# A change to a kernel

A Trainium2 kernel in raw Bass. Each change is traced through the code before it is run; then its result is given, and at the end why.

## The inputs

From the reference program:

~~~python
kernel_name = 'mk_sandwich_d1_jaxref_r4_ce00f2'
~~~

The reference program's inputs, by name, type and shape:

~~~text
L0_attn_x: float32 [8, 1024, 256]
L0_attn_norm_w: float32 [256]
L0_attn_in_proj_w: float32 [3080, 256]
L0_attn_conv_w: float32 [2560, 4]
L0_attn_conv_b: float32 [2560]
L0_attn_dt_bias: float32 [8]
L0_attn_A_log: float32 [8]
L0_attn_D_skip: float32 [8]
L0_attn_gnorm_w: float32 [512]
L0_attn_out_proj_w: float32 [256, 512]
L0_ffn_W_up: float32 [1024, 256]
L0_ffn_W_down: float32 [256, 1024]
L0_ffn_W_q: float32 [512, 256]
L0_ffn_keys: float32 [4, 64, 2, 64]
L0_ffn_down_embed: float32 [1024, 256]
L0_ffn_up_embed: float32 [1024, 256]
~~~

## The kernel

This version passes the check below. Parts that the changes do not touch are left out, as marked.

~~~python
from contextlib import ExitStack
import concourse.bass as bass
from concourse import mybir
P = 128
ALU = mybir.AluOpType
ACT = mybir.ActivationFunctionType
BF16 = mybir.dt.bfloat16
F32 = mybir.dt.float32
U32 = mybir.dt.uint32
AX_X = mybir.AxisListType.X
D = 256
DK = D // P
# ... lines 13 to 15 left out
INNER = HEADS * HD
# ... lines 17 to 20 left out
CH = 2
TOK = CH * CHUNK
# ... lines 23 to 25 left out
FF = 1024
FT = FF // P
# ... lines 28 to 39 left out
    def __init__(self, sem, per=1):
        self.sem, self.per = sem, per
    def at(self, group, k=0):
        return group * self.per + k + 1
def later(group):
    return not (isinstance(group, int) and group == 0)
# ... lines 46 to 53 left out
def sandwich(nc, x, in_wT, norm_w, conv_w, conv_b, dt_bias, A_log, D_skip, gnorm_w, out_wT,
             upT, downT, wq, keysT, down_eT, up_e, out):
    NG = x.shape[0] // TOK
# ... lines 57 to 59 left out
    with ExitStack() as ctx:
# ... lines 61 to 67 left out
        w_out = sb("w_out", [P, INNER // P, D])
        w_up = sb("w_up", [P, DK, FF])
        w_down = sb("w_down", [P, FT, D])
        w_de = sb("w_de", [P, DK, EXPERTS])
        w_ue = sb("w_ue", [P, ET, D])
# ... lines 73 to 85 left out
        keep_tab = sb("keep_tab", [P, 2, NG])
        half_neg = sb("half_neg", [P, 2 * CH])
        x_in = sb("x_in", [P, CH, D])
        x_res = sb("x_res", [P, CH, D])
        u = sb("u", [P, CH, D])
        hn = sb("hn", [P, CH, D])
# ... lines 92 to 126 left out
        rsy = sb("rsy", [P, CH])
# ... lines 128 to 138 left out
        yv = sb("yv", [P, CH, INNER])
        ssq = sb("ssq", [P, CH])
        yT = sb("yT", [P, INNER])
        v = sb("v", [P, CH, D])
        x1 = sb("x1", [P, CH, D])
        x1_late = sb("x1_late", [P, CH, D])
        h2T = sb("h2T", [P, DK, TOK])
        hid = sb("hid", [P, FT, TOK])
# ... lines 147 to 165 left out
        f = sb("f", [P, CH, D])
# ... lines 167 to 170 left out
        banks = [ctx.enter_context(nc.psum_tensor(f"bank{i}", [P, 512], F32)) for i in range(6)]
        ring, pairb, yb, f0 = banks[0:2], banks[2:4], banks[4], banks[5]
# ... lines 173 to 184 left out
        hn_done, hT_ps, hT_sb = sig("hn_done"), sig("hT_ps"), sig("hT_sb")
        dt_ps, dt_sb, dt_abs, dte_done, da_done = (sig(n) for n in ("dt_ps", "dt_sb", "dt_abs", "dte_done", "da_done"))
        cum_ps, cum_sb, cum_diff, ecum_done = (sig(n) for n in ("cum_ps", "cum_sb", "cum_diff", "ecum_done"))
# ... lines 188 to 191 left out
        X_ps, X_sb, z_ps, z_done = sig("X_ps", CH), sig("X_sb", CH), sig("z_ps", CH), sig("z_done", CH)
        Bt_ps, Bt_sb = sig("Bt_ps", 2 * CH), sig("Bt_sb", 2 * CH)
        sc_ps, sL_done = sig("sc_ps", 2 * CH), sig("sL_done", 2 * CH)
        Yi_ps, Yi_read = sig("Yi_ps", CH), sig("Yi_read", CH)
        Xdt_done, Xw_done, DX_done = sig("Xdt_done", CH), sig("Xw_done", CH), sig("DX_done", CH)
        S_ps, H_scaled, H_done, H_kept = sig("S_ps", CH), sig("H_scaled", CH), sig("H_done", CH), sig("H_kept")
        bounds_done = sig("bounds_done")
        Yn_ps, Yn_read = sig("Yn_ps", CH), sig("Yn_read", CH)
        y_done, sq_done = sig("y_done", CH), sig("sq_done", CH)
        yT_ps, yT_sb = sig("yT_ps", CH), sig("yT_sb", CH)
        rooty, out_ps, out_read = sig("rooty"), sig("out_ps", CH), sig("out_read")
# ... lines 203 to 206 left out
        up_ps, up_done = sig("up_ps", FT // 2), sig("up_done", FT // 2)
# ... lines 208 to 222 left out
        def _(sp):
# ... lines 224 to 232 left out
            sp.dma_start(xbcT[0:64, 0:2, :], keysT).then_inc(loaded_c, 16)
            sp.dma_start(w_in[:], in_wT).then_inc(loaded_in, 16)
            sp.dma_start(w_out[:], out_wT).then_inc(loaded_out, 16)
            sp.dma_start(w_up[:], upT).then_inc(loaded_w, 16)
            sp.dma_start(w_de[:], down_eT).then_inc(loaded_w, 16)
            sp.dma_start(w_down[:], downT).then_inc(loaded_w, 16)
            sp.dma_start(w_ue[:], up_e).then_inc(loaded_w, 16)
            def rows_of(g, more):
                if later(g):
                    sp.wait_ge(xres_read.sem, xres_read.at(g - 1))
                sp.dma_start(x_res[:], xv[g]).then_inc(xres_loaded, 16)
                if more:
                    sp.wait_ge(x_read.sem, x_read.at(g))
                    sp.dma_start(x_in[:], xv[g + 1]).then_inc(x_loaded, 16)
            def store(e):
                sp.wait_ge(o_done.sem, o_done.at(e))
# ... lines 249 to 259 stand in the diff
        @block.gpsimd
        def _(pool):
            own = Steps()
            nc.gpsimd.memset(tri[:], 1.0).then_inc(own_pool, own.one())
            nc.gpsimd.memset(ones[:], 1.0).then_inc(own_pool, own.one())
            nc.gpsimd.memset(ident[:], 0.0).then_inc(own_pool, own.one())
            nc.gpsimd.memset(mask_b[:], 0.0).then_inc(own_pool, own.one())
            nc.gpsimd.memset(zero_b[:], 0.0).then_inc(own_pool, own.one())
            nc.gpsimd.memset(halo[:], 0.0).then_inc(own_pool, own.one())
            nc.gpsimd.memset(H[:], 0.0).then_inc(own_pool, own.one())
            nc.gpsimd.memset(minus1[:], -1.0).then_inc(own_pool, own.one())
            nc.gpsimd.memset(half_neg[:], -0.5).then_inc(own_pool, own.one())
            nc.gpsimd.memset(keep_tab[:, 0], FLT_MAX).then_inc(own_pool, own.one())
            nc.gpsimd.memset(keep_tab[:, 1], -FLT_MAX).then_inc(own_pool, own.one())
            pool.wait_ge(own_pool, own.n)
            nc.gpsimd.memset(keep_tab[:, :, 0:NG:SEQ], 0.0).then_inc(own_pool, own.one())
# ... lines 276 to 289 left out
            def mixer_norm(g):
                pool.wait_ge(stats1.sem, stats1.at(g))
                pool.sem_inc(arrived_pool, 1)
                nc.gpsimd.tensor_scalar(ve[:, 0:CH], mv1[:, :, 1], EPS, None, ALU.add).then_inc(own_pool, own.one())
                nc.gpsimd.tensor_scalar(ve[:, CH:], mv1[:, :, 1], 1.0 + EPS, EPS * EPS, ALU.mult, ALU.add)\
                    .then_inc(own_pool, own.one())
                pool.wait_ge(own_pool, own.n)
                if later(g):
                    pool.wait_ge(hn_done.sem, hn_done.at(g - 1))
                    pool.wait_ge(u_done.sem, u_done.at(g - 1))
                nc.gpsimd.tensor_tensor(rs12[:], ve[:], half_neg[:], ALU.pow).then_inc(own_pool, own.one())
                pool.sem_inc(arrived_pool, 1)
                nc.gpsimd.tensor_scalar(neg_mean[:], mv1[:, :, 0], -1.0, None, ALU.mult).then_inc(own_pool, own.one())
                pool.wait_ge(own_pool, own.n)
                nc.gpsimd.tensor_tensor(shift12[:].rearrange("p (n c) -> p n c", n=2),
                                        rs12[:].rearrange("p (n c) -> p n c", n=2), bc(neg_mean[:], 1, 2), ALU.mult)\
                    .then_inc(root1.sem, 1)
            def mixer_halo(g):
                pool.wait_ge(halo_kept.sem, halo_kept.at(g))
                if later(g):
                    pool.wait_ge(conv_done.sem, conv_done.at(g - 1, TILES - 1))
                nc.gpsimd.tensor_tensor(halo_sum[:], halo[:], cw[:, :, 0:1].to_broadcast([P, TILES, TAPS - 1]), ALU.mult)\
                    .then_inc(own_pool, own.one())
                nc.gpsimd.tensor_tensor(halo_part[:], halo[:, :, 1:], cw[:, :, 1:2].to_broadcast([P, TILES, TAPS - 2]),
                                        ALU.mult).then_inc(own_pool, own.one())
                pool.wait_ge(own_pool, own.n)
                nc.gpsimd.tensor_tensor(halo_sum[:, :, 0:2], halo_sum[:, :, 0:2], halo_part[:], ALU.add)\
                    .then_inc(own_pool, own.one())
                pool.wait_ge(own_pool, own.n)
                nc.gpsimd.tensor_tensor(halo_part[:, :, 0:1], halo[:, :, 2:3], cw[:, :, 2:3], ALU.mult)\
                    .then_inc(own_pool, own.one())
                pool.wait_ge(own_pool, own.n)
                nc.gpsimd.tensor_tensor(halo_sum[:, :, 0:1], halo_sum[:, :, 0:1], halo_part[:, :, 0:1], ALU.add)\
                    .then_inc(halo_summed.sem, 1)
# ... lines 324 to 360 left out
            def mixer_cum(g):
                pool.wait_ge(cum_sb.sem, cum_sb.at(g))
# ... lines 363 to 368 left out
            def mixer_keep(g):
                pool.wait_ge(bounds_done.sem, bounds_done.at(g))
                if later(g):
                    pool.wait_ge(H_done.sem, H_done.at(g - 1, CH - 1))
# ... lines 373 to 389 left out
            def mixer_decay(g, c):
                if c == 0:
                    pool.wait_ge(H_kept.sem, H_kept.at(g))
                else:
                    pool.wait_ge(H_done.sem, H_done.at(g, c - 1))
# ... lines 395 to 405 left out
            def mixer_root_y(g):
# ... lines 407 to 411 left out
                nc.gpsimd.tensor_tensor(rsy[:], vey[:], half_neg[:, 0:CH], ALU.pow).then_inc(rooty.sem, 1)
# ... lines 413 to 451 left out
                        pool.wait_ge(cls_done.sem, cls_done.at(e, c))
                        pool.wait_ge(W_part.sem, W_part.at(e, c * (RH - 1) + RH - 2))
                        nc.gpsimd.tensor_tensor(W[:, EXPERTS - 1:], W[:, EXPERTS - 1:], clsum[:, c:c + 1], ALU.add)\
                            .then_inc(W_done.sem, 1)
            def do_group(g, e, f, n):
                a, b, c = g is not None, e is not None, f is not None
                if a:
                    mixer_dt_abs(g)
                if b:
                    tail_root4(e)
                if c:
                    collect(f, 0, 2, 3)
                if a:
                    mixer_dt(g)
                    mixer_keep(g)
                if c:
# ... lines 468 to 475 stand in the diff
                    mixer_decay(g, 0)
                if c:
                    tail_root(f, statsf, mvf, vf, rsf, rootf)
                if a:
                    mixer_scale(g, 1)
                    mixer_skip(g, 1)
                    mixer_decay(g, 1)
                if b:
# ... lines 484 to 497 stand in the diff
                pool.sem_clear(own_pool)
                own.restart()
            mixer_norm(0)
            mixer_halo(0)
            do_group(0, None, None, 1)
            do_group(1, 0, None, 2)
            do_group(2, 1, 0, 3)
            with pool.Fori(3, NG - 1) as g:
                do_group(g, g - 1, g - 2, g + 1)
            do_group(NG - 1, NG - 2, NG - 3, None)
            do_group(None, NG - 1, NG - 2, None)
            do_group(None, None, NG - 1, None)
        @block.scalar
        def _(act):
            own = Steps()
            act.wait_ge(loaded_c, 16 * 9)
# ... lines 514 to 516 left out
            for k in range(DK):
                act.wait_ge(simw_ps, k + 1)
                nc.scalar.activation(w_sim[:, k, :], ring[k][:, :], ACT.Copy).then_inc(own_act, own.one())
# ... lines 520 to 524 left out
            def mixer_norm(g, t):
                act.wait_ge(root1.sem, root1.at(g))
                if t is not None:
                    act.wait_ge(h2T_ps.sem, h2T_ps.at(t))
                elif later(g):
                    act.wait_ge(hT_ps.sem, hT_ps.at(g - 1))
                for c in range(CH):
                    last = nc.scalar.activation(hn[:, c, :], x_in[:, c, :], ACT.Identity,
                                                scale=rs12[:, CH + c:CH + c + 1], bias=shift12[:, CH + c:CH + c + 1])
                last.then_inc(hn_done.sem, 1)
            def mixer_u(g):
                act.wait_ge(root1.sem, root1.at(g))
                if later(g):
                    act.wait_ge(out_read.sem, out_read.at(g - 1))
                for c in range(CH):
                    last = nc.scalar.activation(u[:, c, :], x_in[:, c, :], ACT.Identity,
                                                scale=rs12[:, c:c + 1], bias=shift12[:, c:c + 1])
                last.then_inc(u_done.sem, 1)
                act.wait_ge(u_done.sem, u_done.at(g))
# ... lines 544 to 549 stand in the diff
                act.wait_ge(dt_ps.sem, dt_ps.at(g))
                if later(g):
                    act.wait_ge(da_done.sem, da_done.at(g - 1))
                nc.scalar.activation(dtp[:], yb[:, 0:CH * HEADS].rearrange("p (c h) -> p c h", c=CH), ACT.Copy)\
                    .then_inc(dt_sb.sem, 1)
            def mixer_dt_exp(g):
                act.wait_ge(dt_abs.sem, dt_abs.at(g))
                nc.scalar.activation(dte[:], dt1[:], ACT.Exp, scale=-1.0).then_inc(dte_done.sem, 1)
            def silu(g, j):
                act.wait_ge(conv_done.sem, conv_done.at(g, 2 * j + 1))
                nc.scalar.activation(xbcT[:, 2 * j:2 * j + 2, :], acc[:, j % 2], ACT.Silu)\
                    .then_inc(silu_done.sem, 1)
            def mixer_pair(g, j):
                r = j % 2
                ps = ring[j % 2]
                act.wait_ge(pair_ps.sem, pair_ps.at(g, j))
                if j == 0:
                    act.wait_ge(halo_summed.sem, halo_summed.at(g))
                nc.scalar.activation(halo[:, 2 * j:2 * j + 2, :],
                                     ps[:].rearrange("p (a t) -> p a t", a=2)[:, :, TOK - TAPS + 1:], ACT.Copy)\
# ... lines 570 to 577 left out
            def mixer_cum(g):
# ... lines 579 to 581 left out
                nc.scalar.activation(cum[:, 0:3:2],
                                     yb[:, 0:2 * CH * HEADS].rearrange("p (a c h) -> p a c h", a=2, c=CH), ACT.Copy)\
                    .then_inc(cum_sb.sem, 1)
            def mixer_exp(g):
                act.wait_ge(cum_diff.sem, cum_diff.at(g))
                if later(g):
                    act.wait_ge(H_done.sem, H_done.at(g - 1, CH - 1))
                nc.scalar.activation(ecum[:], cum[:], ACT.Exp).then_inc(ecum_done.sem, 1)
            def mixer_decay(g, c):
                for q in range(2):
                    act.wait_ge(rows_ps.sem, rows_ps.at(g, 2 * c + q))
                    k = 2 * c + q
                    if k >= 2 or later(g):
                        act.wait_ge(sL_done.sem, sL_done.at(g, k - 2))
                    for i in range(4):
                        h = 4 * q + i
                        last = nc.scalar.activation(Ldec[:, h, :], pairb[q][:, i * P:(i + 1) * P], ACT.Exp,
                                                    bias=ncum[:, c, h:h + 1])
                    last.then_inc(decay_done.sem, 1)
            def mixer_move(g, c):
# ... lines 602 to 606 left out
                nc.scalar.activation(Xt[:], ring[c][:], ACT.Copy).then_inc(X_sb.sem, 1)
            def mixer_B(g, c):
                for q in range(2):
                    act.wait_ge(Bt_ps.sem, Bt_ps.at(g, 2 * c + q))
                    if c or later(g):
                        act.wait_ge(S_ps.sem, S_ps.at(g, c - 1))
                    nc.scalar.activation(Btok[:, 4 * q:4 * q + 4, :],
                                         pairb[q][:].rearrange("p (h t) -> p h t", h=4), ACT.Copy)\
                        .then_inc(Bt_sb.sem, 1)
            def mixer_z(g, c):
                act.wait_ge(z_ps.sem, z_ps.at(g, c))
                if later(g):
                    act.wait_ge(sq_done.sem, sq_done.at(g - 1, c))
                nc.scalar.activation(zs[:, c], ring[c][:], ACT.Silu).then_inc(z_done.sem, 1)
            def mixer_square(g, c):
                act.wait_ge(y_done.sem, y_done.at(g, c))
                if c == 0 and later(g):
                    act.wait_ge(rooty.sem, rooty.at(g - 1))
                nc.scalar.activation(zs[:, c], yv[:, c], ACT.Square, accum_out=ssq[:, c:c + 1])\
                    .then_inc(sq_done.sem, 1)
            def mixer_yT(g, c):
# ... lines 628 to 634 stand in the diff
                for c in range(CH):
                    last = nc.scalar.activation(hn[:, c, :], x1[:, c, :], ACT.Identity, scale=rs4[:, c:c + 1],
                                                bias=shift4[:, c:c + 1])
                last.then_inc(h2_done.sem, 1)
            def tail_keep(t):
                act.wait_ge(xres_read.sem, xres_read.at(t))
                if later(t):
                    act.wait_ge(o_done.sem, o_done.at(t - 1))
                nc.scalar.activation(x1_late[:], x1[:], ACT.Copy).then_inc(x1_kept.sem, 1)
            def tail_h2T(t):
                act.wait_ge(h2T_ps.sem, h2T_ps.at(t))
                if later(t):
                    act.wait_ge(A_ps.sem, A_ps.at(t - 1, CH - 1))
                nc.scalar.activation(h2T[:], yb[:].rearrange("p (k t) -> p k t", k=DK), ACT.Copy)\
                    .then_inc(h2T_sb.sem, 1)
            def ffn_sim(e, c):
                act.wait_ge(sim_ps.sem, sim_ps.at(e, c))
                if later(e):
                    act.wait_ge(earg_done.sem, earg_done.at(e - 1))
                nc.scalar.activation(sim[:, c].rearrange("p a h k -> p (a h k)"), yb[:], ACT.Copy)\
                    .then_inc(sim_sb.sem, 1)
            def ffn_up(e, j):
# ... lines 657 to 659 left out
                nc.scalar.activation(hid[:, 2 * j:2 * j + 2, :], yb[:].rearrange("p (a t) -> p a t", a=2), ACT.Silu)\
                    .then_inc(up_done.sem, 1)
# ... lines 662 to 677 left out
            def ffn_WT(e, c):
                for q in range(2):
# ... lines 680 to 682 left out
                    elif later(e):
                        act.wait_ge(f_ps.sem, f_ps.at(e - 1))
                    nc.scalar.activation(WT[:, 4 * q:4 * q + 4, :],
                                         pairb[q][:].rearrange("p (h t) -> p h t", h=4), ACT.Copy)\
                        .then_inc(WT_sb.sem, 1)
            def ffn_out(e):
# ... lines 689 to 691 left out
                nc.scalar.activation(f[:], f0[:].rearrange("p (c d) -> p c d", c=CH), ACT.Copy).then_inc(f_sb.sem, 1)
            def do_group(g, e, f, n):
                a, b, c = g is not None, e is not None, f is not None
# ... lines 695 to 731 left out
                    ffn_experts(f, 1, 3)
                if b:
                    ffn_up(e, 1)
                pairs(7)
                if b:
                    ffn_exp(e)
                if a:
                    mixer_cum(g)
                pairs(8)
                if b:
                    ffn_up(e, 2)
                pairs(9)
                if b:
                    ffn_up(e, 3)
                if a:
                    silu(g, PAIRS - 2)
                    silu(g, PAIRS - 1)
# ... lines 749 to 757 stand in the diff
                    mixer_B(g, 0)
                if a:
                    mixer_move(g, 1)
                    mixer_decay(g, 1)
                    mixer_square(g, 0)
                    mixer_B(g, 1)
                if b:
                    tail_keep(e)
                    ffn_experts(e, 0, 0, 1)
                if a:
                    mixer_yT(g, 0)
                    mixer_square(g, 1)
                    mixer_yT(g, 1)
# ... lines 771 to 778 stand in the diff
            mixer_norm(0, None)
            mixer_hT(0)
            mixer_u(0)
            do_group(0, None, None, 1)
            do_group(1, 0, None, 2)
            do_group(2, 1, 0, 3)
            with act.Fori(3, NG - 1) as g:
                do_group(g, g - 1, g - 2, g + 1)
            do_group(NG - 1, NG - 2, NG - 3, None)
            do_group(None, NG - 1, NG - 2, None)
            do_group(None, None, NG - 1, None)
        @block.vector
        def _(dve):
            own = Steps()
            V = nc.vector
            dve.wait_ge(loaded_c, 16 * 9)
# ... lines 795 to 804 left out
            def mixer_stats(g):
                dve.wait_ge(x_loaded, 16 * (g + 1))
                if later(g):
                    dve.wait_ge(root1.sem, root1.at(g - 1))
                for c in range(CH):
                    V.bn_stats(lnst[:, c, :], x_in[:, c, :]).then_inc(own_dve, own.one())
                dve.wait_ge(own_dve, own.n)
                for c in range(CH):
                    last = V.bn_aggr(mv1[:, c, :], lnst[:, c, :])
                last.then_inc(stats1.sem, 1)
                if later(g):
                    dve.wait_ge(halo_kept.sem, halo_kept.at(g - 1))
                    dve.wait_ge(H_kept.sem, H_kept.at(g - 1))
                V.tensor_copy(keep[:].unsqueeze(2), keep_tab[:, :, bass.ds(g, 1)]).then_inc(bounds_done.sem, 1)
                dve.wait_ge(bounds_done.sem, bounds_done.at(g))
                if later(g):
                    dve.wait_ge(halo_taken.sem, halo_taken.at(g - 1, PAIRS - 1))
                V.tensor_scalar(halo[:], halo[:], keep[:, 0:1], keep[:, 1:2], ALU.min, ALU.max)\
                    .then_inc(halo_kept.sem, 1)
            def mixer_conv(g, j):
                r = j % 2
                ps = ring[r]
# ... lines 827 to 846 left out
            def mixer_scores(g, c):
                for q in range(2):
# ... lines 849 to 852 left out
                    V.tensor_tensor(sL[:, 4 * q:4 * q + 4, :], pairb[q][:].rearrange("p (h t) -> p h t", h=4),
                                    Ldec[:, 4 * q:4 * q + 4, :], ALU.mult).then_inc(sL_done.sem, 1)
            def mixer_state(g, c):
# ... lines 856 to 859 left out
                V.tensor_tensor(heads3(yv[:, c]), heads3(ring[1 - c][:]), bc(ecum[:, 0, c, :], 2, HD), ALU.mult)\
                    .then_inc(Yi_read.sem, 1)
            def mixer_step(g, c):
                dve.wait_ge(H_scaled.sem, H_scaled.at(g, c))
                dve.wait_ge(S_ps.sem, S_ps.at(g, c))
                V.tensor_tensor(H[:], H[:], ring[c][:], ALU.add).then_inc(H_done.sem, 1)
            def mixer_gate(g, c):
                dve.wait_ge(Yi_read.sem, Yi_read.at(g, c))
                dve.wait_ge(Yn_ps.sem, Yn_ps.at(g, c))
                V.tensor_tensor(yv[:, c], yv[:, c], yb[:], ALU.add).then_inc(Yn_read.sem, 1)
                dve.wait_ge(Yn_read.sem, Yn_read.at(g, c))
                dve.wait_ge(z_done.sem, z_done.at(g, c))
                V.tensor_tensor(yv[:, c], yv[:, c], zs[:, c], ALU.mult).then_inc(y_done.sem, 1)
            def tail_sum(t):
                dve.wait_ge(rooty.sem, rooty.at(t))
                dve.wait_ge(u_done.sem, u_done.at(t))
                dve.wait_ge(out_ps.sem, out_ps.at(t, CH - 1))
# ... lines 877 to 883 stand in the diff
                for c in range(CH):
                    V.bn_stats(sumst[:, c, :], v[:, c, :]).then_inc(own_dve, own.one())
                dve.wait_ge(own_dve, own.n)
                for c in range(CH):
                    last = V.bn_aggr(mv2[:, c, :], sumst[:, c, :])
                last.then_inc(stats3.sem, 1)
            def tail_residual(t):
                dve.wait_ge(root3.sem, root3.at(t))
                for c in range(CH):
                    V.tensor_scalar(v[:, c, :], v[:, c, :], mv2[:, c, 0:1], rs3[:, c:c + 1],
                                    ALU.subtract, ALU.mult).then_inc(own_dve, own.one())
                dve.wait_ge(own_dve, own.n)
                dve.wait_ge(xres_loaded, 16 * (t + 1))
                if later(t):
                    dve.wait_ge(x1_kept.sem, x1_kept.at(t - 1))
                    dve.wait_ge(h2_done.sem, h2_done.at(t - 1))
# ... lines 900 to 1004 left out
            def do_group(g, e, f, n):
                a, b, c = g is not None, e is not None, f is not None
# ... lines 1007 to 1009 left out
                            mixer_conv(g, j)
                conv(0)
                if b:
                    tail_residual(e)
                conv(1)
                if c:
                    ffn_last(f, 1)
                    ffn_mask(f, 1, 0)
                conv(2)
                if c:
                    ffn_times(f, 1, 0)
                conv(3)
                if c:
                    for h in range(1, RH):
                        ffn_mask(f, 1, h)
                        ffn_times(f, 1, h)
                conv(4)
# ... lines 1027 to 1032 stand in the diff
                    ffn_stats(f)
                if a:
                    mixer_scores(g, 0)
                    mixer_state(g, 0)
                if b:
                    ffn_last(e, 0)
                    ffn_mask(e, 0, 0)
                if c:
                    ffn_store(f)
                if a:
                    mixer_gate(g, 0)
                    mixer_step(g, 0)
                if b:
                    ffn_times(e, 0, 0)
                    ffn_mask(e, 0, 1)
                if a:
                    mixer_scores(g, 1)
                if b:
                    ffn_times(e, 0, 1)
                if a:
                    mixer_state(g, 1)
                if b:
                    ffn_mask(e, 0, 2)
                if a:
                    mixer_gate(g, 1)
                if b:
# ... lines 1059 to 1066 stand in the diff
                if a:
                    tail_sum(g)
                dve.wait_ge(own_dve, own.n)
                dve.sem_clear(own_dve)
                own.restart()
            mixer_stats(0)
            dve.wait_ge(loaded_out, 16)
            for k in range(INNER // P):
                V.tensor_scalar(w_out[:, k, :], w_out[:, k, :], gw[:, k:k + 1], None, ALU.mult)\
                    .then_inc(own_dve, own.one())
            dve.wait_ge(own_dve, own.n)
            dve.sem_inc(folded, 1)
            do_group(0, None, None, 1)
            do_group(1, 0, None, 2)
            do_group(2, 1, 0, 3)
            with dve.Fori(3, NG - 1) as g:
                do_group(g, g - 1, g - 2, g + 1)
            do_group(NG - 1, NG - 2, NG - 3, None)
            do_group(None, NG - 1, NG - 2, None)
            do_group(None, None, NG - 1, None)
        @block.tensor
        def _(pe):
            mm = nc.tensor.matmul
            pe.wait_ge(consts, 1)
            pe.wait_ge(loaded_c, 16 * 9)
            for k in range(DK):
                for s in range(2 * RH):
                    last = mm(ring[k][:, s * KEYS:(s + 1) * KEYS], hid[0:64, s, k * P:(k + 1) * P],
                              xbcT[0:64, 0:2, :].rearrange("p a (b k) -> p (a b) k", k=KEYS)[:, s, :],
                              start=True, stop=True)
# ... lines 1097 to 1106 stand in the diff
                                                   hn[:, c, k * P:(k + 1) * P], ident[:])
# ... lines 1108 to 1113 stand in the diff
                                  w_in[:, k, INNER + XBC:], start=k == 0, stop=k == DK - 1)
                last.then_inc(dt_ps.sem, 1)
            def mixer_pair(g, j):
# ... lines 1117 to 1126 stand in the diff
                    pe.wait_ge(conv_done.sem, conv_done.at(g, 2 * j - 3))
                for a in range(2):
                    at = INNER + (2 * j + a) * P
                    for k in range(DK):
                        last = mm(ring[j % 2][:, a * TOK:(a + 1) * TOK], w_in[:, k, at:at + P], hT[:, k, :],
                                  start=k == 0, stop=k == DK - 1)
                last.then_inc(pair_ps.sem, 1)
            def mixer_cum(g, e):
                pe.wait_ge(da_done.sem, da_done.at(g))
                if e is not None:
                    pe.wait_ge(up_done.sem, up_done.at(e, 1))
                n = CH * HEADS
                mm(yb[:, 0:n], tri[:], da[:].rearrange("p c h -> p (c h)"), start=True, stop=True)
                mm(yb[:, n:2 * n], ones[:], da[:].rearrange("p c h -> p (c h)"), start=True, stop=True)\
                    .then_inc(cum_ps.sem, 1)
            def mixer_z(g, c):
                pe.wait_ge(conv_done.sem, conv_done.at(g, 2 * (2 + c) + 1))
                for k in range(DK):
                    last = mm(ring[c][:], hT[:, k, c * P:(c + 1) * P], w_in[:, k, 0:INNER],
                              start=k == 0, stop=k == DK - 1)
                last.then_inc(z_ps.sem, 1)
            def mixer_rows(g, c, f):
# ... lines 1149 to 1156 stand in the diff
                        last = mm(pairb[q][:, i * P:(i + 1) * P], da[:, c, h:h + 1].to_broadcast([P, P]), tri[:],
                                  start=False, stop=i == 3)
                    last.then_inc(rows_ps.sem, 1)
            def mixer_X(g, c):
                pe.wait_ge(silu_done.sem, silu_done.at(g, XP - 1))
                if c == 0:
                    pe.wait_ge(conv_done.sem, conv_done.at(g, TILES - 3))
                else:
                    pe.wait_ge(Yi_read.sem, Yi_read.at(g, 0))
                for i in range(INNER // P):
                    last = nc.tensor.transpose(ring[c][:, i * P:(i + 1) * P],
                                               xbcT[:, i, c * P:(c + 1) * P], ident[:])
                last.then_inc(X_ps.sem, 1)
            def mixer_B(g, c):
                pe.wait_ge(silu_done.sem, silu_done.at(g, XP + BP - 1))
                for q in range(2):
                    pe.wait_ge(decay_done.sem, decay_done.at(g, 2 * c + q))
                    for i in range(4):
                        last = nc.tensor.transpose(pairb[q][:, i * P:(i + 1) * P],
                                                   xbcT[:, INNER // P + 4 * q + i, c * P:(c + 1) * P], ident[:])
                    last.then_inc(Bt_ps.sem, 1)
            def mixer_Yi(g, c):
# ... lines 1179 to 1182 left out
                else:
                    pe.wait_ge(H_done.sem, H_done.at(g, c - 1))
                for h in range(HEADS):
                    last = mm(ring[1 - c][:, h * HD:(h + 1) * HD],
                              xbcT[:, INNER // P + HEADS + h, c * P:(c + 1) * P], H[:, h * HD:(h + 1) * HD],
                              start=True, stop=True)
                last.then_inc(Yi_ps.sem, 1)
            def mixer_scores(g, c):
                for q in range(2):
                    pe.wait_ge(Bt_sb.sem, Bt_sb.at(g, 2 * c + q))
                    for i in range(4):
                        h = 4 * q + i
                        last = mm(pairb[q][:, i * P:(i + 1) * P], xbcT[:, INNER // P + h, c * P:(c + 1) * P],
                                  xbcT[:, INNER // P + HEADS + h, c * P:(c + 1) * P], start=True, stop=True)
                    last.then_inc(sc_ps.sem, 1)
            def mixer_S(g, c):
                pe.wait_ge(Xw_done.sem, Xw_done.at(g, c))
                pe.wait_ge(X_sb.sem, X_sb.at(g, c))
                for h in range(HEADS):
# ... lines 1202 to 1210 stand in the diff
                    pe.wait_ge(cum_sb.sem, cum_sb.at(g))
                pe.wait_ge(DX_done.sem, DX_done.at(g, c))
                mm(yb[:], ident[:], DX[:], start=True, stop=False)
                pe.wait_ge(Xdt_done.sem, Xdt_done.at(g, c))
                pe.wait_ge(sL_done.sem, sL_done.at(g, 2 * c + 1))
                for h in range(HEADS):
                    last = mm(yb[:, h * HD:(h + 1) * HD], sL[:, h, :], Xdt[:, h * HD:(h + 1) * HD],
                              start=False, stop=h == HEADS - 1)
# ... lines 1219 to 1237 stand in the diff
                pe.wait_ge(h2_done.sem, h2_done.at(t))
                if g is not None:
                    pe.wait_ge(dt_sb.sem, dt_sb.at(g))
                else:
                    pe.wait_ge(Yn_read.sem, Yn_read.at(t, CH - 1))
                for c in range(CH):
                    for k in range(DK):
                        last = nc.tensor.transpose(yb[:, k * TOK + c * P:k * TOK + (c + 1) * P],
                                                   hn[:, c, k * P:(k + 1) * P], ident[:])
                last.then_inc(h2T_ps.sem, 1)
            def ffn_sim(e, c):
                if c == 0:
                    pe.wait_ge(h2T_sb.sem, h2T_sb.at(e))
                else:
                    pe.wait_ge(sim_sb.sem, sim_sb.at(e, 0))
                for k in range(DK):
                    last = mm(yb[:], h2T[:, k, c * P:(c + 1) * P], w_sim[:, k, :], start=k == 0, stop=k == DK - 1)
                last.then_inc(sim_ps.sem, 1)
            def ffn_A(e, c):
                if c or later(e):
                    pe.wait_ge(Z_done.sem, Z_done.at(e, c * RH - 1))
                for q in range(2):
                    for k in range(DK):
                        last = mm(fA[:, q * 512:(q + 1) * 512], h2T[:, k, c * P:(c + 1) * P],
                                  w_de[:, k, q * 512:(q + 1) * 512],
                                  start=k == 0, stop=k == DK - 1)
                last.then_inc(A_ps.sem, 1)
            def ffn_up(e, j, g=None):
                if j == 0:
                    pe.wait_ge(sim_sb.sem, sim_sb.at(e, 1))
                elif g is not None:
                    pe.wait_ge(cum_sb.sem, cum_sb.at(g))
                else:
                    pe.wait_ge(up_done.sem, up_done.at(e, j - 1))
                for a in range(2):
                    for k in range(DK):
                        last = mm(yb[:, a * TOK:(a + 1) * TOK], w_up[:, k, (2 * j + a) * P:(2 * j + a + 1) * P],
                                  h2T[:, k, :], start=k == 0, stop=k == DK - 1)
                last.then_inc(up_ps.sem, 1)
            def ffn_WT(e, c, g):
                pe.wait_ge(W_done.sem, W_done.at(e, c))
# ... lines 1279 to 1286 stand in the diff
                    last.then_inc(WT_ps.sem, 1)
            def ffn_down(e, c):
                if c == 0:
                    pe.wait_ge(up_done.sem, up_done.at(e, FT // 2 - 1))
                    if later(e):
                        pe.wait_ge(f_sb.sem, f_sb.at(e - 1))
                    mm(f0[:], zero_b[:], mask_b[:].rearrange("p h t -> p (h t)"), start=True, stop=False)
                for i in range(FT):
                    last = mm(f0[:, c * D:(c + 1) * D], hid[:, i, c * P:(c + 1) * P], w_down[:, i, :],
                              start=False, stop=False)
                last.then_inc(down_ps.sem, 1)
            def ffn_out(e, c):
                for q in range(2):
                    pe.wait_ge(WT_sb.sem, WT_sb.at(e, 2 * c + q))
                    for i in range(4):
                        last = mm(f0[:, c * D:(c + 1) * D], WT[:, 4 * q + i, :], w_ue[:, 4 * q + i, :], start=False,
                                  stop=c == CH - 1 and q == 1 and i == 3)
                last.then_inc(out_part.sem if c == 0 else f_ps.sem, 1)
            def do_group(g, e, f, n):
                a, b, c = g is not None, e is not None, f is not None
# ... lines 1307 to 1334 left out
                if c:
                    ffn_WT(f, 0, f if e is None else e)
# ... lines 1337 to 1341 left out
                    ffn_out(f, 0)
                if a:
                    mixer_cum(g, e)
                pairs(8)
                if b:
                    ffn_up(e, 2, g)
                pairs(9)
                if b:
                    ffn_up(e, 3)
                if a:
                    mixer_X(g, 0)
                if c:
                    ffn_WT(f, 1, None)
                if b:
                    ffn_A(e, 0)
                if a:
# ... lines 1358 to 1383 stand in the diff
            do_group(2, 1, 0, 3)
            with pe.Fori(3, NG - 1) as g:
                do_group(g, g - 1, g - 2, g + 1)
            do_group(NG - 1, NG - 2, NG - 3, None)
            do_group(None, NG - 1, NG - 2, None)
            do_group(None, None, NG - 1, None)
def layouts(i):
    import numpy as np
    def tiles(wT):
        return np.ascontiguousarray(wT.reshape(-1, P, wT.shape[1]).transpose(1, 0, 2))
    def every(a):
        return np.ascontiguousarray(np.broadcast_to(a, (P, a.shape[0])))
    i = {k.replace("L0_", ""): np.asarray(a) for k, a in i.items()}
    return dict(
        x=i["attn_x"].reshape(-1, D),
        in_wT=tiles(i["attn_in_proj_w"].T),
# ... lines 1400 to 1409 left out
        wq=np.ascontiguousarray(i["ffn_W_q"].reshape(2 * RH, 64, D).transpose(1, 0, 2)),
# ... lines 1411 to 1427 left out
~~~

## The check

Each version is built for the chip and then run in the instruction-level simulator with its race detector on. The run must end, and the outputs must be finite and agree with the reference within bounds. A version can fail by a data race, a semaphore race, a deadlock, NaN or inf, wrong values, a read of memory that it has not written, or a refusal by the build. The simulator fills memory that was never written with NaN and refuses most reads of bytes that still belong to an earlier tile.

## Change 1, to the kernel above

~~~diff
--- before.py
+++ after.py
@@ -249,11 +249,11 @@
                 sp.dma_start(ov[e], f[:]).then_inc(stored, 16)
             rows_of(0, True)
             rows_of(1, True)
-            store(0)
             with sp.Fori(2, NG - 1) as g:
                 rows_of(g, True)
-                store(g - 1)
+                store(g - 2)
             rows_of(NG - 1, False)
+            store(NG - 3)
             store(NG - 2)
             store(NG - 1)
             sp.wait_ge(stored, 16 * NG)
@@ -468,8 +468,12 @@
                     collect(f, 1, 1, 2, 3)
                 if a:
                     mixer_cum(g)
+                if n is not None:
+                    mixer_norm(n)
                 if b:
                     weigh(e, 0, 0, 1, 2, 3)
+                if n is not None:
+                    mixer_halo(n)
                 if a:
                     mixer_scale(g, 0)
                     mixer_skip(g, 0)
@@ -484,14 +488,10 @@
                     weigh(e, 1, 0, 1)
                 if a:
                     mixer_root_y(g)
-                if n is not None:
-                    mixer_norm(n)
                 if b:
                     collect(e, 0, 1)
                 if a:
                     tail_root(g, stats3, mv2, ve3, rs3, root3)
-                if n is not None:
-                    mixer_halo(n)
                 if b:
                     weigh(e, 1, 2, 3)
                 pool.wait_ge(own_pool, own.n)
@@ -544,6 +544,8 @@
                 act.sem_inc(x_read.sem, 1)
             def mixer_hT(g):
                 act.wait_ge(hT_ps.sem, hT_ps.at(g))
+                if later(g):
+                    act.wait_ge(z_ps.sem, z_ps.at(g - 1, CH - 1))
                 nc.scalar.activation(hT[:], yb[:].rearrange("p (k t) -> p k t", k=DK), ACT.Copy)\
                     .then_inc(hT_sb.sem, 1)
             def mixer_dt(g):
@@ -628,7 +630,7 @@
                 act.wait_ge(yT_ps.sem, yT_ps.at(g, c))
                 if c or later(g):
                     act.wait_ge(out_ps.sem, out_ps.at(g, c - 1))
-                nc.scalar.activation(yT[:], ring[c][:], ACT.Copy).then_inc(yT_sb.sem, 1)
+                nc.scalar.activation(yT[:], pairb[c][:], ACT.Copy).then_inc(yT_sb.sem, 1)
             def tail_norm(t, g):
                 act.wait_ge(root4.sem, root4.at(t))
                 act.wait_ge(hT_ps.sem, hT_ps.at(t if g is None else g))
@@ -749,9 +751,13 @@
                     mixer_move(g, 0)
                 if c:
                     ffn_WT(f, 1)
+                if n is not None:
+                    mixer_norm(n, e)
                 if a:
                     mixer_exp(g)
                     mixer_decay(g, 0)
+                if n is not None:
+                    mixer_hT(n)
                 if c:
                     ffn_out(f)
                 if a:
@@ -771,8 +777,6 @@
                 if b:
                     ffn_experts(e, 0, 2)
                 if n is not None:
-                    mixer_norm(n, e)
-                    mixer_hT(n)
                     mixer_u(n)
                 if b:
                     ffn_experts(e, 0, 3)
@@ -877,7 +881,7 @@
                 if later(t):
                     dve.wait_ge(xres_read.sem, xres_read.at(t - 1))
                 for c in range(CH):
-                    last = V.scalar_tensor_tensor(v[:, c, :], ring[0][:, c * D:(c + 1) * D], rsy[:, c:c + 1],
+                    last = V.scalar_tensor_tensor(v[:, c, :], pairb[0][:, c * D:(c + 1) * D], rsy[:, c:c + 1],
                                                   u[:, c, :], ALU.mult, ALU.add)
                 last.then_inc(out_read.sem, 1)
                 dve.wait_ge(out_read.sem, out_read.at(t))
@@ -1027,6 +1031,8 @@
                 if b:
                     ffn_best(e)
                 conv(5, 6, 7, 8, 9)
+                if n is not None:
+                    mixer_stats(n)
                 if b:
                     ffn_choose(e)
                 if c:
@@ -1059,8 +1065,6 @@
                     ffn_times(e, 0, 2)
                 if a:
                     mixer_step(g, 1)
-                if n is not None:
-                    mixer_stats(n)
                 if b:
                     ffn_mask(e, 0, 3)
                     ffn_times(e, 0, 3)
@@ -1097,10 +1101,12 @@
                 last.then_inc(simw_ps, 1)
             pe.wait_ge(simw_sb, 1)
             pe.wait_ge(folded, 1)
-            def mixer_hT(g):
+            def mixer_hT(g, e):
                 pe.wait_ge(hn_done.sem, hn_done.at(g))
-                if later(g):
-                    pe.wait_ge(Yn_read.sem, Yn_read.at(g - 1, CH - 1))
+                if e is not None:
+                    pe.wait_ge(up_done.sem, up_done.at(e, FT // 2 - 1))
+                elif later(g):
+                    pe.wait_ge(cum_sb.sem, cum_sb.at(g - 1))
                 for c in range(CH):
                     for k in range(DK):
                         last = nc.tensor.transpose(yb[:, k * TOK + c * P:k * TOK + (c + 1) * P],
@@ -1108,6 +1114,8 @@
                 last.then_inc(hT_ps.sem, 1)
             def mixer_dt(g):
                 pe.wait_ge(hT_sb.sem, hT_sb.at(g))
+                if later(g):
+                    pe.wait_ge(Yn_read.sem, Yn_read.at(g - 1, CH - 1))
                 for c in range(CH):
                     for k in range(DK):
                         last = mm(yb[:, c * HEADS:(c + 1) * HEADS], hT[:, k, c * P:(c + 1) * P],
@@ -1117,10 +1125,10 @@
                 if j == 0:
                     pe.wait_ge(hT_sb.sem, hT_sb.at(g))
                     if later(g):
-                        pe.wait_ge(out_read.sem, out_read.at(g - 1))
+                        pe.wait_ge(Yi_read.sem, Yi_read.at(g - 1, CH - 1))
                 elif j == 1:
                     if later(g):
-                        pe.wait_ge(yT_sb.sem, yT_sb.at(g - 1, CH - 1))
+                        pe.wait_ge(H_done.sem, H_done.at(g - 1, CH - 1))
                 elif j in (4, 5):
                     pe.wait_ge(z_done.sem, z_done.at(g, j - 4))
                 else:
@@ -1149,8 +1157,13 @@
                 for q in range(2):
                     if c == 0 and f is not None:
                         pe.wait_ge(WT_sb.sem, WT_sb.at(f, CH + q))
-                    elif c or later(g):
-                        pe.wait_ge(sL_done.sem, sL_done.at(g, 2 * (c - 1) + q))
+                    elif c:
+                        pe.wait_ge(sL_done.sem, sL_done.at(g, q))
+                    elif later(g):
+                        if q == 0:
+                            pe.wait_ge(out_read.sem, out_read.at(g - 1))
+                        else:
+                            pe.wait_ge(yT_sb.sem, yT_sb.at(g - 1, CH - 1))
                     mm(pairb[q][:], ident_b[:], mask_b[:].rearrange("p h t -> p (h t)"), start=True, stop=False)
                     for i in range(4):
                         h = 4 * q + i
@@ -1202,9 +1215,11 @@
                     last = mm(ring[c][:, h * HD:(h + 1) * HD], Btok[:, h, :], Xw[:, h * HD:(h + 1) * HD],
                               start=True, stop=True)
                 last.then_inc(S_ps.sem, 1)
-            def mixer_Yn(g, c, e):
+            def mixer_Yn(g, c, e, n):
                 if c:
                     pe.wait_ge(Yn_read.sem, Yn_read.at(g, c - 1))
+                elif n is not None:
+                    pe.wait_ge(hT_sb.sem, hT_sb.at(n))
                 elif e is not None:
                     pe.wait_ge(up_done.sem, up_done.at(e, FT // 2 - 1))
                 else:
@@ -1219,19 +1234,16 @@
                 last.then_inc(Yn_ps.sem, 1)
             def mixer_yT(g, c):
                 pe.wait_ge(y_done.sem, y_done.at(g, c))
-                if c == 0:
-                    pe.wait_ge(Yi_read.sem, Yi_read.at(g, CH - 1))
-                else:
-                    pe.wait_ge(H_done.sem, H_done.at(g, CH - 1))
+                pe.wait_ge(sL_done.sem, sL_done.at(g, 2 * (CH - 1) + c))
                 for i in range(INNER // P):
-                    last = nc.tensor.transpose(ring[c][:, i * P:(i + 1) * P], yv[:, c, i * P:(i + 1) * P],
+                    last = nc.tensor.transpose(pairb[c][:, i * P:(i + 1) * P], yv[:, c, i * P:(i + 1) * P],
                                                ident[:])
                 last.then_inc(yT_ps.sem, 1)
             def mixer_out(g, c):
                 pe.wait_ge(folded, 2)
                 pe.wait_ge(yT_sb.sem, yT_sb.at(g, c))
                 for i in range(INNER // P):
-                    last = mm(ring[0][:, c * D:(c + 1) * D], yT[:, i * P:(i + 1) * P], w_out[:, i, :],
+                    last = mm(pairb[0][:, c * D:(c + 1) * D], yT[:, i * P:(i + 1) * P], w_out[:, i, :],
                               start=i == 0, stop=i == INNER // P - 1)
                 last.then_inc(out_ps.sem, 1)
             def tail_h2T(t, g):
@@ -1279,8 +1291,10 @@
                 for q in range(2):
                     if c:
                         pe.wait_ge(WT_sb.sem, WT_sb.at(e, q))
+                    elif q == 0:
+                        pe.wait_ge(out_read.sem, out_read.at(g))
                     else:
-                        pe.wait_ge(sL_done.sem, sL_done.at(g, 2 * (CH - 1) + q))
+                        pe.wait_ge(yT_sb.sem, yT_sb.at(g, CH - 1))
                     for i in range(4):
                         last = nc.tensor.transpose(pairb[q][:, i * P:(i + 1) * P],
                                                    W[:, (4 * q + i) * P:(4 * q + i + 1) * P], ident[:])
@@ -1358,26 +1372,26 @@
                     mixer_rows(g, 0, f)
                 if c:
                     ffn_out(f, 1)
+                if n is not None:
+                    mixer_hT(n, e)
                 if a:
                     mixer_B(g, 0)
                     mixer_scores(g, 0)
                     mixer_Yi(g, 0)
-                    mixer_Yn(g, 0, e)
+                    mixer_Yn(g, 0, e, n)
                     mixer_X(g, 1)
                     mixer_rows(g, 1, f)
                     mixer_S(g, 0)
                     mixer_B(g, 1)
                     mixer_scores(g, 1)
                     mixer_Yi(g, 1)
-                    mixer_Yn(g, 1, e)
+                    mixer_Yn(g, 1, e, n)
                     mixer_yT(g, 0)
                     mixer_S(g, 1)
                     mixer_out(g, 0)
                     mixer_yT(g, 1)
                     mixer_out(g, 1)
-                if n is not None:
-                    mixer_hT(n)
-            mixer_hT(0)
+            mixer_hT(0, None)
             do_group(0, None, None, 1)
             pe.wait_ge(loaded_w, 16 * 4)
             do_group(1, 0, None, 2)
~~~

### Trace

1. Hunks in order.
 - SP: the store of group e moves one trip later.
 - Pool: `mixer_norm(n)` and `mixer_halo(n)` move up, behind `mixer_cum(g)` and the first `weigh`.
 - Act `mixer_hT` gains a `z_ps` wait; act yT reads `pairb[c]`, formerly `ring[c]`.
 - Act `mixer_norm(n, e)` and `mixer_hT(n)` move up around `mixer_decay(g, 0)`.
 - Vector: `tail_sum` reads `pairb[0]`; `mixer_stats(n)` moves to just after the last conv.
 - PE: `mixer_hT(n, e)` moves up with new `yb` waits, and dt, pair, rows, Yn, yT and WT waits change.

2. SP counts, with o_done(e) produced in group e+2. Loop g=2 stores 0, a middle g stores g-2, and g=NG-2 stores NG-4. NG-3, NG-2 and NG-1 follow, so there are NG stores and the final wait `16 * NG` matches. Does a store block a load that the earlier stats need? `mixer_stats(n)` in group g wants x_in(g+1), issued by `rows_of(g)`. Before it stands `store(g-3)`, whose o_done comes in group g-1. `rows_of(g)` needs xres_read(g-1), tied to `tail_residual(e)` near conv(0) of group g, and x_read(g), made by act in group g-1. Both precede the stats. For g=2, `rows_of(2)` no longer sits behind `store(0)`, whose `ffn_store(0)` now follows `mixer_stats(3)`. No cycle here.

3. Vector `mixer_stats(n)` waits root1(g), halo_kept(g), H_kept(g) and halo_taken(g, PAIRS-1). Pool runs `mixer_keep(g)` before `mixer_cum(g)` and before `mixer_norm(n)`, and act takes halo 9 in pairs(9). So `keep` is rewritten only after both its visible users, and `halo` only after all act copies. Act's first halo write in turn waited halo_summed(g). The moved `own.one()` calls keep trace order, and the closing own_dve wait still precedes the clear.

4. Pool `mixer_norm(n)` overwrites rs12 after hn_done(g) and u_done(g), both from group g-1's act work. `mixer_halo(n)` waits halo_kept(n) and `conv_done.at(g, TILES - 1)`, reached before vector's stats. Can pool wait for something behind it? The stats need only work before `ffn_choose(e)`; pool's later `weigh(e, ...)` is not needed by them. That suspicion fails.

5. Act `mixer_norm(n, e)` writes hn. The reader in the same group is `tail_h2T(e)`, covered by `h2T_ps.at(t)`; with e None, hT_ps(n-1) covers it. In the next group `tail_norm` waits hT_ps of its own g, the transposes of this hn. With g None it waits hT_ps(NG-1), also right.

6. Is hT overwritten while pairs of g still read it? The z wait alone covers only z, since pairs 4 and 5 wait z_done, placing z before pairs 6 to 9. However, act itself waited `pair_ps.at(g, j)` for j=9 in pairs(9), before `mixer_hT(n)` in its stream. The Trainium skill's TensorE page says matmuls complete in program order, so the dt, pair and z reads are finished.

7. Bank yb. Sequence in group g: dt(g), h2T(e), sim, up, cum(g), up(e,3), hT(n), Yn(g,0), Yn(g,1), dt(n).
 - hT(n) waits up_done(e,3), and `ffn_up(e, 2, g)` already waited cum_sb(g).
 - In group 0, e is None and n=1: the wait is cum_sb(0), the last use.
 - Yn(g,0) waits hT_sb(n), Yn(g,1) waits Yn_read(g,0), and dt(n) now waits Yn_read(g,1).
 - Last group: n None, Yn waits up_done(e,3). `mixer_hT(0, None)` waits neither.
 Every pair of users has a closing read.

8. Ring banks. Late order: X(0) on 0, Yi(0) on 1, X(1) on 1, S(0) on 0, Yi(1) on 0, S(1) on 1. Yi(g,1) waits H_done(g,0), freeing S(0); S(g,1) waits X_sb(g,1). Final reader of ring[0] is Yi_read(g,1), which pair 0 now waits. Final reader of ring[1] is H_done(g,1), which pair 1 waits. Did the old out_read wait protect anything else? xbcT readers on PE precede pair(n) in PE order; zs has its sq_done wait; yv is rewritten by vector only after `tail_sum` waited out_ps(g,1), behind both yT transposes. u is protected by act's own out_read wait.

9. Pair banks. Scores(g,1) are read by sL_done 2 and 3. yT(c) waits `2 * (CH - 1) + c`, which is 2 for pairb[0] and 3 for pairb[1]. out(0) writes pairb[0] after yT_sb(0), out(1) its other 256 columns after yT_sb(1). The second `start=True` clears written bits of a bank whose first half is finished; the PSUM page says the data stay. yT SBUF for c=1 waits out_ps(g,0). `tail_sum` reads one PSUM operand after out_ps(g,1), legal for vector.

10. Next users of pairb. In group g, `ffn_WT(f, 0, e)` has e=g-1: q=0 waits out_read(g-1), q=1 waits yT_sb(g-1,1). rows(g,0) then waits WT_sb(f, 2+q). Group 1 has f None, and rows(1,0) waits out_read(0) and yT_sb(0,1). Group 0 needs neither. In the final group (None, None, NG-1), WT waits out_read(NG-1), which does not cover WT(NG-2,1). `ffn_out(NG-2, 1)` on the PE already waited WT_sb(NG-2, 2+q), so the suspicion closes.

11. Cycle check over the new block. PE reaches hT(n) after X(g,0), WT(f,1), rows(g,0) and ffn_out(f,1). Act needs X_ps(0), WT_ps(f,1), root1(n), then cum_diff(g) and rows_ps, then hT_ps(n). Pool makes cum_diff before `mixer_norm(n)`. PE's B(g,0) waits decay_done, issued by act before its hT copy, and Yn(0) waits that copy. Vector's `ffn_stats(f)` follows its stats, so act's `ffn_out(f)` placed after hT blocks nothing earlier. Act's `mixer_u(n)` waits out_read(g) at its old place. No loop forms. Bodies of some helpers (pool lines 363-368 and 373-389, act 602-606) are left out and unchanged.

12. No fault is found. The riskiest new access is the early transpose of hn into yb between up(e,3) and Yn(g,0); it is closed by `up_done.at(e, FT // 2 - 1)` in front and `hT_sb.at(n)` behind. The forecast is that the version passes, with residual doubt over the left-out helper lines.

Verdict before the run: it passes the check (chance of passing: 88 in 100).

### Result

The version passed the check. It also gave the right result on a Trainium2 chip.

## Why change 1 passed

A near version deadlocked:

~~~text
DeadlockException: Deadlock detected!
simulate(): machine quiescent with 5 timeline(s) still parked — deadlock:
  Core 0: DVE waits for SP, SP waits for DVE.
  The program has branches, so an instruction said to be still to come may never run.
  Core 0: DVE is stuck at I-3109 (EventSemaphore, just before kernel.py:814): x_loaded (Sem108) is 48 and must be >= 64. SP I-95 (DMACopy, kernel.py:246) would add 16, but comes 8 instructions after I-76, where SP is stuck.
[cut]
~~~

From that version to this one:

~~~diff
--- before.py
+++ after.py
@@ -250,9 +250,9 @@
             rows_of(0, True)
             rows_of(1, True)
-            store(0)
             with sp.Fori(2, NG - 1) as g:
                 rows_of(g, True)
-                store(g - 1)
+                store(g - 2)
             rows_of(NG - 1, False)
+            store(NG - 3)
             store(NG - 2)
             store(NG - 1)
~~~

The weakest place is the order of loads and stores on SP after `mixer_stats(n)` moved ahead of `ffn_store(f)` on the vector engine. In group 2 the stats are `mixer_stats(3)`, waiting for `x_loaded` ≥ 16·(3+1) = 64. The loads for rows 0, 1 and 2 give 48; the fourth comes from `rows_of(2, True)`, the first trip of the SP loop.

In the near version `store(0)` stands before that loop and waits for `o_done` of group 0. With f = 0 in group 2, `ffn_store(0)` follows `mixer_stats(3)`, so each queue waits for the other. The message shows this: `x_loaded` is 48 and must be ≥ 64, and the DMA that would add 16 comes after I-76, where SP is stuck. That I-76 is the wait inside `store(0)` is likely; the message does not name its semaphore.

Here `rows_of(2)` precedes `store(0)`, now `store(g - 2)` at g = 2. In a middle trip the store ahead of `rows_of(g)` is `store(g-3)`, whose result comes in group g-1. `store(NG - 3)` after the loop completes the NG stores.

The rule comes from the code and the message: a queue runs in order, so a wait must not stand before the load that its own producer needs. The simulator passed this version, and a separate chip run gave the right result.

The trace in hindsight. Step 2 decided it: it noted that `rows_of(2)` "no longer sits behind `store(0)`", exactly the cycle of the near version. Step 6 has one false step: "The z wait alone covers only z". Matmuls complete in program order, and `mixer_z(g, 1)` waits for `conv_done` of tile 7, which needs pair 3; the wait therefore also covers dt and pairs 0 to 3. Its later `pair_ps` argument for j = 9 still closes the place. Step 11 rests on left-out lines for where pool makes `cum_diff`, and step 2 for where `o_done` and `xres_read` are incremented. The pass settles the doubt about the unprinted helper bodies for the simulated run; the chip result is a separate observation.

To carry over. When a consumer's wait for a load moves earlier on its engine, check every store wait ahead of that load on the issuing queue, in the first loop trip as well as a middle one, for a result that the consumer produces only afterwards.
